# A change to a kernel

A Trainium2 kernel in raw Bass. Each change is traced through the code before it is run; then its result is given, and at the end why.

## The inputs

From the reference program:

~~~python
kernel_name = 'mk_flamingo_gated_d2_seqx_r8_421dc9'
~~~

The reference program's inputs, by name, type and shape:

~~~text
x: float32 [4, 256, 256]
ctx_1024: float32 [4, 256, 128]
mask_BxS2_bf1: bool [4, 256]
g_xattn: float32 [2]
g_ffn: float32 [2]
L0_xattn_in_proj_w: float32 [256, 128]
L0_xattn_conv_w: float32 [256, 1, 4]
L0_xattn_conv_b: float32 [256]
L0_xattn_x_proj_w: float32 [40, 256]
L0_xattn_dt_proj_w: float32 [256, 8]
L0_xattn_dt_proj_b: float32 [256]
L0_xattn_A_log: float32 [256, 16]
L0_xattn_D: float32 [256]
L0_ffn_gate_w: float32 [64, 256]
L0_ffn_wg: float32 [64, 256, 96]
L0_ffn_wu: float32 [64, 256, 96]
L0_ffn_wd: float32 [64, 96, 256]
L1_xattn_Wq: float32 [256, 2048]
L1_xattn_Wk: float32 [128, 1024]
L1_xattn_Wv: float32 [128, 1024]
L1_xattn_Wo: float32 [2048, 256]
L1_ffn_w1: float32 [1024, 256]
L1_ffn_b1: float32 [1024]
L1_ffn_ln_g: float32 [1024]
L1_ffn_ln_b: float32 [1024]
L1_ffn_w2: float32 [256, 1024]
L1_ffn_b2: float32 [256]
~~~

## The kernel

This version passes the check below. Parts that the changes do not touch are left out, as marked.

~~~python
from contextlib import ExitStack
import concourse.bass as bass
from concourse import mybir
ALU = mybir.AluOpType
ACT = mybir.ActivationFunctionType
AX = mybir.AxisListType
F32 = mybir.dt.float32
F32R = mybir.dt.float32r
BF16 = mybir.dt.bfloat16
I32 = mybir.dt.int32
U32 = mybir.dt.uint32
U8 = mybir.dt.uint8
P = 128
class Chain:
    def __init__(self, engine, sem):
        self.engine, self.sem, self.base, self.n = engine, sem, 0, 0
    def step(self, ins):
        self.n += 1
        ins.then_inc(self.sem, 1)
    def wait(self, back=0):
# ... lines 21 to 24 left out
B, L, H, DM = 4, 256, 256, 128
NT = B * L // P
NS, NCONV, DTR = 16, 4, 8
DT = H // P
E, K, CAP, I = 64, 8, 64, 96
SLOTS = E * CAP
NH, NKV, DH = 16, 8, 128
FI = 1024
FT = FI // P
EPS = 1e-5
MAGIC = 12582912.0
# ... lines 36 to 41 left out
def build_program(nc, t, out):
    with ExitStack() as ctx:
        mamba_scope = ExitStack()
        def sb(name, shape, dt=F32, scope=ctx):
            return scope.enter_context(nc.sbuf_tensor(name, shape, dt))
        def sem(name):
            return ctx.enter_context(nc.semaphore(name))
        ps = ctx.enter_context(nc.psum_tensor("ps", [P, 8, 512], F32))
# ... lines 50 to 55 left out
        before = sb("before", [P, P], BF16)
        mhalf = sb("mhalf", [P, 8])
# ... lines 58 to 63 left out
        tg = sb("tg", [P, 4])
        stats = sb("stats", [P, NT, 6])
        mv = sb("mv", [P, NT, 2])
# ... lines 67 to 77 left out
        ebuf = sb("ebuf", [P, 8 * H])
# ... lines 79 to 130 left out
        wmean = sb("wmean", [P, 2])
# ... lines 132 to 185 left out
        spare_act = sb("spare_act", [P, 2])
# ... lines 187 to 193 stand in the diff
        pinv = sb("pinv", [P, 2, 2])
# ... lines 195 to 199 left out
        hbuf = flat_a[:, 0:2 * FI].rearrange("p (a n) -> p a n", a=2)
        lng, lnb, b1v = (flat_a[:, k * FI:(k + 1) * FI] for k in (2, 3, 4))
        b2v = flat_b[:, 0:H]
        xq = flat_b[:, H:2 * H].bitcast(BF16)
        xqT = flat_b[:, 2 * H:3 * H].bitcast(BF16)
        hq = flat_b[:, 3 * H:7 * H].bitcast(BF16)
        hqT = flat_b[:, 7 * H:11 * H].bitcast(BF16)
        yb = flat_b[:, 11 * H:13 * H].rearrange("p (a n) -> p a n", a=2)
        xnT3 = [sb(f"xnT3_{k}", [P, 2, 2, L], F32R) for k in range(2)]
# ... lines 209 to 214 stand in the diff
        fms = sb("fms", [P, 2, 2])
        frm = sb("frm", [P, 2, 2])
        famax = sb("famax", [P, 2, 2])
        fqs = sb("fqs", [P, 2, 2])
# ... lines 219 to 224 stand in the diff
        d_zero, d_kv, d_qo, d_ffn = sem("d_zero"), sem("d_kv"), sem("d_qo"), sem("d_ffn")
        d_w = [sem(f"d_w{k}") for k in range(RING)]
        down_landed = ((d_ctx, 16), (d_mask, 16), (d_x, 16), (d_win, 32))
# ... lines 228 to 238 stand in the diff
        dtraw_done, sp_exp, sp_u, sp_ln, dt_ready = (sem("dtraw_done"), sem("sp_exp"), sem("sp_u"), sem("sp_ln"),
# ... lines 240 to 270 left out
        s_done, s_masked, p_exp, p_inv, p_ready = (sem("s_done"), sem("s_masked"), sem("p_exp"), sem("p_inv"),
                                                   sem("p_ready"))
        pT_in_psum, pT_ready = sem("pT_in_psum"), sem("pT_ready")
        av_done, o_hi, o_ready, o_added = sem("av_done"), sem("o_hi"), sem("o_ready"), sem("o_added")
        x3_ready = sem("x3_ready")
        f_var = [sem("f_var0"), sem("f_var1")]
        f_root = [sem("f_root0"), sem("f_root1")]
        f_q, f_qT_in_psum, f_qT, f_h_done = sem("f_q"), sem("f_qT_in_psum"), sem("f_qT"), sem("f_h_done")
        f_h, f_silu, f_hn, f_scaled = sem("f_h"), sem("f_silu"), sem("f_hn"), sem("f_scaled")
        f_act = sem("f_act")
# ... lines 281 to 287 stand in the diff
        block = ctx.enter_context(nc.Block())
        def wait_count(engine, s, n):
            if not isinstance(n, int) or n > 0:
                engine.wait_ge(s, n)
        def bank(k):
            return ps[:, k, :]
# ... lines 294 to 388 left out
        def _(pool):
# ... lines 390 to 489 left out
            def normalise(b, h):
# ... lines 491 to 493 left out
                nc.gpsimd.tensor_tensor(pn[:, h % 2], pr[:, h % 2],
                                        pinv[:, h % 2, :].unsqueeze(2).to_broadcast([P, 2, L]), ALU.mult)\
                    .then_inc(p_ready, 1)
            def root_of(b, which, k):
                src, dst = ((fve, frt), (fms, frm))[k]
# ... lines 499 to 504 stand in the diff
                nc.gpsimd.tensor_tensor(dst[:, which, k:k + 1], src[:, which, k:k + 1], mhalf[:, 0:1], ALU.pow)\
                    .then_inc(f_root[which], 1)
# ... lines 507 to 509 left out
            for slot in range(NH * B + 5):
# ... lines 511 to 513 left out
                if b + 1 < B:
# ... lines 515 to 537 left out
                    if h == 12:
# ... lines 539 to 555 stand in the diff
            tail_root(1, 1, 1)
        @block.scalar
        def _(act):
            chain = Chain(act, act_steps)
            A = nc.scalar.activation
            act.wait_ge(zeros_ready, 2)
# ... lines 562 to 568 left out
            A(winT[:, 0], bank(5).rearrange("p (k e) -> p k e", k=NCONV), ACT.Copy).then_inc(winT_ready, 1)
            act.wait_ge(d_small, 144)
            def gate_rows(hb):
                for c in range(4 * hb, 4 * hb + 4):
                    A(sz[:, c, :], x[:, c, :], ACT.Silu, scale=rstd[:, c:c + 1], bias=nmr[:, c:c + 1])
            for hb in range(2):
# ... lines 575 to 581 stand in the diff
                gate_rows(hb)
            act.wait_ge(xdbl_done, 2)
            xdbl = ps[:, 4:6, :].rearrange("p a b -> p (a b)")
            for rows in (slice(64, 128), slice(0, 32)):
                A(split[rows, :], xdbl[rows, :], ACT.Copy).then_inc(split_high, 1)
            A(tg[:], gates[:], ACT.Tanh).then_inc(tg_ready, 1)
            A(amat[:], alog[:], ACT.Exp).then_inc(a_exp, 1)
            for d in range(DT):
                act.wait_ge(dtraw_done, 2 * d + 2)
                chain.link(A(sp[2 * d][:], ps[:, 2 * d:2 * d + 2, :].rearrange("p a b -> p (a b)"), ACT.Abs,
                             bias=dtb[:, d:d + 1]))
# ... lines 593 to 712 left out
            def exps(b, h):
# ... lines 714 to 716 left out
                for tt in range(2):
                    last = A(pr[:, h % 2, tt, :], sneg[:, h % 2, tt, :], ACT.Exp, scale=-1.0,
                             bias=smin[:, h % 2, tt:tt + 1], accum_out=psum_[:, h % 2, tt:tt + 1])
# ... lines 720 to 725 left out
            def o_high(b, h):
                i = NH * b + h
                act.wait_ge(av_done, i + 1)
                wait_count(act, o_added, i - 1)
                A(oT[0][:, h % 2], bank(3 + 2 * (h % 2))[:, 0:L], ACT.Copy).then_inc(o_hi, 1)
            def preload(at, function):
                A(spare_act[:, at:at + 1], mhalf[:, 0:1], function)
            def turned(f):
                act.wait_ge(f_qT_in_psum, f + 1)
# ... lines 735 to 744 stand in the diff
                A(squared, hbuf[:, k, :], ACT.Square, bias=fmean[:, k:k + 1], accum_out=fdev[:, k:k + 1])\
                    .then_inc(f_act, 1)
            def squares(f, k):
                act.wait_ge(f_hn, 2 * f + k + 1)
                act.wait_ge(f_act, 6 * f + 4 + k)
                A(squared, hbuf[:, k, :], ACT.Square, accum_out=fsq[:, k:k + 1]).then_inc(f_act, 1)
            def turned_hidden(f, k):
                act.wait_ge(f_hqT_in_psum, 2 * f + k + 1)
                A(hqT[:, FI * k:FI * k + FI], bank(7 - 5 * k).bitcast(BF16), ACT.Copy).then_inc(f_hqT, 1)
# ... lines 754 to 785 stand in the diff
# ... lines 786 to 788 left out
            for slot in range(NH * B + 5):
# ... lines 790 to 824 left out
# ... lines 825 to 831 stand in the diff
                    if h == 14:
                        context_rows(b + 1)
                for f, at in feeds(slot):
# ... lines 835 to 843 left out
# ... lines 844 to 868 stand in the diff
            pe.wait_ge(d_ctx, 16)
            for k in range(2):
                for j in range(4):
                    last = pe.transpose(ps[:, k, P * j:P * j + P], ctx_tm[:, 4 * k + j, :], ident[:])
# ... lines 873 to 879 stand in the diff
            for hb in range(2):
# ... lines 881 to 887 stand in the diff
                    last = pe.matmul(bank(hb), winT[:, 0, k, :], ctxT[:, 2 * hb:2 * hb + 2, k:k + L],
                                     start=(k == 0), stop=(k == NCONV - 1))
                last.then_inc(conv_done, 1)
# ... lines 891 to 1219 left out
                last.then_inc(f_qT_in_psum, 1)
# ... lines 1221 to 1227 stand in the diff
                    for j in range(2):
                        last = pe.matmul(bank(7 - 5 * n), xqT[:, H * k + P * j:H * k + P * j + P],
# ... lines 1230 to 1246 left out
            def tail_turn_in(k):
# ... lines 1248 to 1251 left out
                                        xq[:, H * k + P * j:H * k + P * j + P], identb[:])
# ... lines 1253 to 1281 stand in the diff
                last.then_inc(f_y, 1)
# ... lines 1283 to 1327 left out
        def _(dve):
            V = nc.vector
            chain = Chain(dve, dve_steps)
            V.memset(zeros[:], 0.0).then_inc(zeros_ready, 1)
            V.memset(ctxT[:, :, 0:PAD], 0.0).then_inc(zeros_ready, 1)
            chain.step(V.memset(xpT[:], 0.0))
            chain.step(V.memset(split[32:64, :], 0.0))
# ... lines 1335 to 1343 stand in the diff
                between()
# ... lines 1345 to 1589 left out
            def gated(g):
                dve.wait_ge(sg_ready, g + 1)
                wait_count(dve, turned_h, g - 1)
                up = bank(2 + g % 2)[:, 0:4 * I].rearrange("p (q i) -> p q i", q=2)[:, :, I:2 * I]
                V.tensor_tensor(hg[:, g % 2], sg[:, g % 2], up, ALU.mult).then_inc(hg_ready, 1)
# ... lines 1595 to 1644 left out
            def hold(at):
                V.memset(spare[:, at:at + 1], 0.0)
# ... lines 1647 to 1700 left out
            def masked(b, h):
# ... lines 1702 to 1705 left out
                for tt in range(2):
                    last = V.tensor_tensor_reduce(sneg[:, h % 2, tt, :], ps[:, 1, L * tt:L * tt + L], mbias[:, b, :],
                                                  -(DH ** -0.5), 3e38, ALU.add, ALU.min,
                                                  accum_out=smin[:, h % 2, tt:tt + 1])
# ... lines 1710 to 1715 left out
            def o_low(b, h):
                i = NH * b + h
                dve.wait_ge(o_hi, i + 1)
                wait_count(dve, o_added, i - 1)
                low(oT[1][:, h % 2], bank(3 + 2 * (h % 2))[:, 0:L], oT[0][:, h % 2], o_ready)
            def add_attention(b):
# ... lines 1722 to 1727 stand in the diff
                    n[0] += 1
                    assert n[0] <= per
                    ins.then_inc(s, 1)
# ... lines 1731 to 1748 stand in the diff
                sync()
                hold(1)
# ... lines 1751 to 1773 stand in the diff
                step(last)
                sync()
                V.tensor_scalar(xq, xf.rearrange("p a h -> p (a h)"), MAGIC, None, ALU.subtract).then_inc(f_q, 1)
            def hidden(f, k):
                dve.wait_ge(f_h_done, 2 * f + k + 1)
                wait_count(dve, f_hq, 2 * f)
                dve.wait_ge(d_kv, 32 + 64)
                for n in range(2):
                    last = V.scalar_tensor_tensor(hbuf[:, k, 512 * n:512 * n + 512], bank(7 - 5 * n),
# ... lines 1783 to 1788 stand in the diff
            def variance(f):
                dve.wait_ge(f_act, 6 * f + 4)
                V.tensor_scalar(fve[:, 1, :], fdev[:], 1.0 / FI, EPS, ALU.mult, ALU.add).then_inc(f_var[1], 1)
            def centred(f, k):
                dve.wait_ge(f_act, 6 * f + 3 + k)
# ... lines 1794 to 1812 left out
            def scale_round(f, k):
                dve.wait_ge(f_back, 9 * f + 9)
                V.tensor_scalar(hbuf[:, k, :], hbuf[:, k, :], fqs[:, 1, k:k + 1], MAGIC, ALU.mult, ALU.add)\
                    .then_inc(f_scaled, 1)
                dve.wait_ge(f_scaled, 2 * f + k + 1)
                V.tensor_scalar(hq[:, FI * k:FI * k + FI], hbuf[:, k, :], MAGIC, None, ALU.subtract)\
                    .then_inc(f_hq, 1)
# ... lines 1820 to 1833 stand in the diff
                    ins.then_inc(s, 1)
                    tail_step[which] += 1
# ... lines 1836 to 1920 stand in the diff
                step, sync = tail_steps(1)
# ... lines 1922 to 1928 stand in the diff
                step, sync = tail_steps(1)
                dve.wait_ge(f_root[1], 2 * B - 2 + 2 + k + 1)
                dve.wait_ge(f_back, tail_at["l", k])
                tail_scales(step, sync, 1, k)
# ... lines 1933 to 1948 stand in the diff
# ... lines 1949 to 1953 left out
            chain.link(V.tensor_scalar(wmean[:], wmean[:], 1.0 / 127.0, None, ALU.mult))
# ... lines 1955 to 1961 stand in the diff
# ... lines 1962 to 1977 left out
                for f, at in feeds(slot):
                    if at == 5 and f < B - 2:
                        front_stats(f)
                    if at == 6:
# ... lines 1982 to 1987 stand in the diff
# ... lines 1988 to 2020 left out
# ... lines 2021 to 2028 stand in the diff
# ... lines 2029 to 2040 left out
                    if at == (19 if f < B - 2 else 17):
# ... lines 2042 to 2074 stand in the diff
            tail_rounded(0, 0)
            tail_rounded(0, 1)
# ... lines 2077 to 2082 stand in the diff
    import numpy as np
# ... lines 2084 to 2098 left out
~~~

## The check

Each version is built for the chip and then run in the instruction-level simulator with its race detector on. The run must end, and the outputs must be finite and agree with the reference within bounds. A version can fail by a data race, a semaphore race, a deadlock, NaN or inf, wrong values, a read of memory that it has not written, or a refusal by the build. The simulator fills memory that was never written with NaN and refuses most reads of bytes that still belong to an earlier tile.

## Change 1, to the kernel above

~~~diff
--- before.py
+++ after.py
@@ -187,7 +187,7 @@
         ve3 = sb("ve3", [P, 2])
         rstd3 = sb("rstd3", [P, 2])
         qT = [sb(f"qT{k}", [P, 2, L], F32R) for k in range(2)]
-        sneg = ebuf[:, 2 * H:6 * H].rearrange("p (a b l) -> p a b l", a=2, b=2)
+        sneg = ebuf[:, 0:4 * H].rearrange("p (a b l) -> p a b l", a=2, b=2)
         smin = sb("smin", [P, 2, 2])
         pr = sb("pr", [P, 2, 2, L])
         psum_ = sb("psum_", [P, 2, 2])
@@ -209,6 +209,8 @@
         cT = [sb(f"cT{k}", [P, 2, L], F32R) for k in range(2)]
         cS = sb("cS", [P, 2, 2, DM])
         squared = flat_a[:, 5 * FI:6 * FI]
+        tanhs = (squared, ebuf[:, 4 * H:8 * H])
+        middles = (ebuf[:, 0:4 * H], tanhs[1])
         xf = xn[:, 4:6, :]
         fve = sb("fve", [P, 2, 2])
         frt = sb("frt", [P, 2, 2])
@@ -219,6 +221,7 @@
         fback = sb("fback", [P, 2, 2])
         fsq = sb("fsq", [P, 2])
         fsum = sb("fsum", [P, 2])
+        fhalf = sb("fhalf", [P, 2, 2])
         fmean = sb("fmean", [P, 2])
         fdev = sb("fdev", [P, 2])
         d_ctx, d_mask, d_win, d_small, d_x = sem("d_ctx"), sem("d_mask"), sem("d_win"), sem("d_small"), sem("d_x")
@@ -228,11 +231,10 @@
         more_landed = (d_zero, 32)
         d_rows = sem("d_rows")
         consts_ready, zeros_ready = sem("consts_ready"), sem("zeros_ready")
-        wink_ready = sem("wink_ready")
         ctxT_in_psum, winT_in_psum, smallT_in_psum = sem("ctxT_in_psum"), sem("winT_in_psum"), sem("smallT_in_psum")
         ctxT_ready, winT_ready, smallT_ready = sem("ctxT_ready"), sem("winT_ready"), sem("smallT_ready")
         conv_done, u_ready = sem("conv_done"), sem("u_ready")
-        in_done, taps_done = sem("in_done"), sem("taps_done")
+        taps_done = sem("taps_done")
         xdbl_done, split_high = sem("xdbl_done"), sem("split_high")
         dtlow_ready, split_ready = sem("dtlow_ready"), sem("split_ready")
         sp_relu, du_ready = sem("sp_relu"), sem("du_ready")
@@ -281,7 +283,8 @@
         f_hq, f_hqT_in_psum, f_hqT, f_y, f_out = (sem("f_hq"), sem("f_hqT_in_psum"), sem("f_hqT"), sem("f_y"),
                                                   sem("f_out"))
         f_mean = sem("f_mean")
-        f_front, f_back, f_end = sem("f_front"), sem("f_back"), sem("f_end")
+        f_front, f_back = sem("f_front"), sem("f_back")
+        f_gated, f_rest, f_last = sem("f_gated"), sem("f_rest"), sem("f_last")
         comb_steps, ln_steps = sem("comb_steps"), sem("ln_steps")
         def feeds(slot):
             return [(f, slot - NH * (f + 1)) for f in range(B - 1) if 0 <= slot - NH * (f + 1) <= 27]
@@ -499,6 +502,18 @@
                 pool.wait_ge(f_var[which], 2 * b + k + 1)
                 nc.gpsimd.tensor_tensor(dst[:, which, :], src[:, which, :], mhalf[:, 0:2], ALU.pow)\
                     .then_inc(f_root[which], 1)
+            def root_front(f):
+                pool.wait_ge(f_var[0], f + 1)
+                nc.gpsimd.tensor_tensor(frt[:, 0, :], fve[:, 0, :], mhalf[:, 0:2], ALU.pow).then_inc(f_root[0], 1)
+            def tail_root_front(k):
+                pool.wait_ge(f_var[0], B + k)
+                nc.gpsimd.tensor_tensor(frt[:, 0, k:k + 1], fve[:, 0, k:k + 1], mhalf[:, 0:1], ALU.pow)\
+                    .then_inc(f_root[0], 1)
+            def rest_rows(f):
+                pool.wait_ge(f_gated, 2 * f + 1)
+                rows = x[:, 2 * f:2 * f + 2, :]
+                nc.gpsimd.tensor_tensor(rows, rows, b2v.unsqueeze(1).to_broadcast([P, 2, H]), ALU.add)\
+                    .then_inc(f_rest, 1)
             def tail_root(which, i, k):
                 src, dst = ((fve, frt), (fms, frm))[i]
                 pool.wait_ge(f_var[which], 2 * B - 2 + 2 * i + k + 1)
@@ -539,17 +554,16 @@
                         root3(b + 1)
                 for f, at in feeds(slot):
                     if at == 5:
-                        root_of(f, 0, 0)
-                    if at == (6 if f < B - 2 else 5):
-                        root_of(f, 0, 1)
+                        root_front(f)
+                    if at == (14 if f < B - 2 else 12):
+                        rest_rows(f)
                     if at == (15 if f < B - 2 else 14):
                         root_of(f, 1, 0)
                     if at == (17 if f < B - 2 else 19):
                         root_of(f, 1, 1)
-            tail_root(0, 0, 0)
-            tail_root(0, 0, 1)
-            tail_root(0, 1, 0)
-            tail_root(0, 1, 1)
+            tail_root_front(0)
+            tail_root_front(1)
+            rest_rows(B - 1)
             tail_root(1, 0, 0)
             tail_root(1, 0, 1)
             tail_root(1, 1, 0)
@@ -575,7 +589,7 @@
                 act.wait_ge(taps_done, hb + 1)
                 A(u[:, 1, 512 * hb:512 * hb + 512], du[:, 1, 512 * hb:512 * hb + 512], ACT.Silu,
                   bias=convb[:, 1:2]).then_inc(u_ready, 1)
-                act.wait_ge(conv_done, hb + 1)
+                act.wait_ge(conv_done, 2 + hb + 1)
                 A(u[:, 0, 512 * hb:512 * hb + 512], bank(hb), ACT.Silu, bias=convb[:, 0:1]).then_inc(u_ready, 1)
                 act.wait_ge(nmr_ready, 1)
                 act.wait_ge(rstd_ready, 1)
@@ -735,10 +749,11 @@
                 A(xqT, bank(2).bitcast(BF16)[:, 0:2 * H], ACT.Copy).then_inc(f_qT, 1)
             def silu(f, k):
                 act.wait_ge(f_h, 2 * f + k + 1)
-                A(hbuf[:, k, :], hbuf[:, k, :], ACT.Silu).then_inc(f_silu, 1)
+                wait_count(act, f_act, 6 * f)
+                A(tanhs[k], hbuf[:, k, :], ACT.Tanh, scale=0.5).then_inc(f_silu, 1)
             def gelu(f, k):
-                act.wait_ge(f_silu, 2 * f + k + 1)
-                A(hbuf[:, k, :], hbuf[:, k, :], ACT.Gelu, accum_out=fsum[:, k:k + 1]).then_inc(f_act, 1)
+                act.wait_ge(f_gated, 2 * f + k + 1)
+                A(hbuf[:, k, :], hbuf[:, k, :], ACT.Gelu, scale=0.5, accum_out=fsum[:, k:k + 1]).then_inc(f_act, 1)
             def deviations(f, k):
                 act.wait_ge(f_mean, f + 1)
                 act.wait_ge(f_act, 6 * f + 2 + k)
@@ -754,32 +769,31 @@
             def tail_turned(k):
                 act.wait_ge(f_qT_in_psum, B + k)
                 A(xqT[:, H * k:H * k + H], bank(k).bitcast(BF16)[:, 0:H], ACT.Copy).then_inc(f_qT, 1)
-            def tail_silu(k, n):
+            def tail_tanh(k, n):
                 act.wait_ge(f_h, 2 * B - 2 + 2 * k + n + 1)
+                act.wait_ge(f_act, 6 * B - 6)
+                A(tanhs[k][:, 512 * n:512 * n + 512], hbuf[:, k, 512 * n:512 * n + 512], ACT.Tanh, scale=0.5)\
+                    .then_inc(f_silu, 1)
+            def tail_gelu(k, n):
+                act.wait_ge(f_gated, 2 * B - 2 + 2 * k + n + 1)
                 part = hbuf[:, k, 512 * n:512 * n + 512]
-                A(part, part, ACT.Silu).then_inc(f_silu, 1)
-            def tail_gelu(k, n):
-                act.wait_ge(f_silu, 2 * B - 2 + 2 * k + n + 1)
-                part = hbuf[:, k, 512 * n:512 * n + 512]
-                A(part, part, ACT.Gelu).then_inc(f_act, 1)
-            def tail_gelu_whole():
-                act.wait_ge(f_silu, 2 * B + 2)
-                A(hbuf[:, 1, :], hbuf[:, 1, :], ACT.Gelu, accum_out=fsum[:, 1:2]).then_inc(f_act, 1)
-            def tail_deviation():
-                act.wait_ge(f_mean, B)
-                A(squared, hbuf[:, 1, :], ACT.Square, bias=fmean[:, 1:2], accum_out=fdev[:, 1:2]).then_inc(f_act, 1)
+                A(part, part, ACT.Gelu, scale=0.5, accum_out=fhalf[:, k, n:n + 1]).then_inc(f_act, 1)
+            def tail_deviation(k):
+                act.wait_ge(f_mean, B + k)
+                act.wait_ge(f_act, 6 * B - 6 + 3 * k + 2)
+                A(squared, hbuf[:, k, :], ACT.Square, bias=fmean[:, k:k + 1], accum_out=fdev[:, k:k + 1])\
+                    .then_inc(f_act, 1)
             def tail_squares(k):
                 act.wait_ge(f_hn, 2 * B - 2 + k + 1)
-                act.wait_ge(f_act, 6 * B - 2 + k)
+                act.wait_ge(f_act, 6 * B + k)
                 A(squared, hbuf[:, k, :], ACT.Square, accum_out=fsq[:, k:k + 1]).then_inc(f_act, 1)
-            def tail_rounded(k, n):
-                act.wait_ge(f_scaled, 2 * B - 2 + 2 * k + n + 1)
-                A(hq[:, FI * k + 512 * n:FI * k + 512 * n + 512], hbuf[:, k, 512 * n:512 * n + 512], ACT.Copy,
-                  bias=-MAGIC).then_inc(f_hq, 1)
-            def tail_turned_hidden(k, n):
-                act.wait_ge(f_hqT_in_psum, 2 * B - 2 + 2 * k + n + 1)
-                A(hqT[:, FI * k + 512 * n:FI * k + 512 * n + 512],
-                  bank((7 - 5 * n, 3 + n)[k]).bitcast(BF16)[:, 0:512], ACT.Copy).then_inc(f_hqT, 1)
+            def tail_rounded(n):
+                act.wait_ge(f_scaled, 2 * B - 2 + n + 1)
+                A(hq[:, 512 * n:512 * n + 512], hbuf[:, 0, 512 * n:512 * n + 512], ACT.Copy, bias=-MAGIC)\
+                    .then_inc(f_hq, 1)
+            def tail_turned_hidden(n):
+                act.wait_ge(f_hqT_in_psum, 2 * B - 2 + n + 1)
+                A(hqT[:, 512 * n:512 * n + 512], bank(5 - 3 * n).bitcast(BF16)[:, 0:512], ACT.Copy).then_inc(f_hqT, 1)
             preload(0, ACT.Exp)
             context_high(0)
             context_rows(0)
@@ -825,7 +839,7 @@
                 if slot < NH * B:
                     exps(b, h)
                 if slot == NH * B:
-                    preload(1, ACT.Silu)
+                    preload(1, ACT.Gelu)
                 if b + 1 < B:
                     if h == 13:
                         norm_high(b + 1)
@@ -844,25 +858,23 @@
                     if at == (17 if f < B - 2 else 15):
                         squares(f, 0)
             tail_turned(0)
+            tail_tanh(0, 0)
+            tail_tanh(0, 1)
             tail_turned(1)
-            tail_silu(0, 0)
-            tail_silu(0, 1)
-            tail_silu(1, 0)
-            tail_silu(1, 1)
             tail_gelu(0, 0)
             tail_gelu(0, 1)
-            tail_gelu_whole()
-            tail_deviation()
+            tail_deviation(0)
+            tail_tanh(1, 0)
+            tail_tanh(1, 1)
+            tail_gelu(1, 0)
+            tail_gelu(1, 1)
+            tail_deviation(1)
             tail_squares(0)
             tail_squares(1)
-            tail_rounded(0, 0)
-            tail_rounded(0, 1)
-            tail_turned_hidden(0, 0)
-            tail_turned_hidden(0, 1)
-            tail_rounded(1, 0)
-            tail_rounded(1, 1)
-            tail_turned_hidden(1, 0)
-            tail_turned_hidden(1, 1)
+            tail_rounded(0)
+            tail_rounded(1)
+            tail_turned_hidden(0)
+            tail_turned_hidden(1)
         @block.tensor
         def _(pe):
             pe.wait_ge(consts_ready, 1)
@@ -873,7 +885,7 @@
                 last.then_inc(ctxT_in_psum, 1)
             pe.wait_ge(d_win, 32)
             pe.transpose(ps[:, 4, 0:P], win[:, 1, :], ident[:]).then_inc(winT_in_psum, 1)
-            pe.wait_ge(wink_ready, 1)
+            pe.wait_ge(zeros_ready, 3)
             for k in range(NCONV):
                 last = pe.transpose(ps[:, 5, P * k:P * k + P], wink[:, 0, k, :], ident[:])
             last.then_inc(winT_in_psum, 1)
@@ -881,7 +893,7 @@
                 pe.wait_ge(ctxT_ready, hb + 1)
                 pe.wait_ge(winT_ready, 1)
                 pe.matmul(bank(2 + hb), winT[:, 1, 0, :], ctxT[:, 2 * hb:2 * hb + 2, PAD:], start=True, stop=True)\
-                    .then_inc(in_done, 1)
+                    .then_inc(conv_done, 1)
             def conv(hb):
                 pe.wait_ge(winT_ready, 2)
                 for k in range(NCONV):
@@ -1221,7 +1233,7 @@
             def into(f, k):
                 if k == 0:
                     pe.wait_ge(f_qT, f + 1)
-                    wait_count(pe, f_end, f)
+                    wait_count(pe, f_out, f)
                 else:
                     pe.wait_ge(f_h, 2 * f + 1)
                 for n in range(2):
@@ -1253,29 +1265,32 @@
                 last.then_inc(f_qT_in_psum, 1)
             def tail_into(k):
                 pe.wait_ge(f_qT, B + k)
-                if k == 0:
-                    pe.wait_ge(f_end, B - 1)
-                else:
+                pe.wait_ge(o_ready, NH * B)
+                if k == 1:
                     pe.wait_ge(pT_ready, NH * B)
-                    pe.wait_ge(o_ready, NH * B)
                 for n in range(2):
                     for j in range(2):
-                        last = pe.matmul(bank((7 - 5 * n, 3 + n)[k]), xqT[:, H * k + P * j:H * k + P * j + P],
+                        last = pe.matmul(bank((5 - 3 * n, 3 + n)[k]), xqT[:, H * k + P * j:H * k + P * j + P],
                                          w1T[:, j, 512 * n:512 * n + 512], start=(j == 0), stop=(j == 1))
                     last.then_inc(f_h_done, 1)
             def tail_turn_hidden(k, n):
-                pe.wait_ge(f_hq, 2 * B - 2 + 2 * k + n + 1)
+                if k == 0:
+                    pe.wait_ge(f_hq, 2 * B - 2 + n + 1)
+                else:
+                    pe.wait_ge(f_last, n + 1)
                 pe.wait_ge(f_h, 2 * B - 2 + 2 * k + n + 1)
                 for j in range(FT // 2):
                     at = FI * k + 512 * n + P * j
-                    last = pe.transpose(bank((7 - 5 * n, 3 + n)[k]).bitcast(BF16)[:, P * j:P * j + P],
+                    last = pe.transpose(bank((5 - 3 * n, 3 + n)[k]).bitcast(BF16)[:, P * j:P * j + P],
                                         hq[:, at:at + P], identb[:])
                 last.then_inc(f_hqT_in_psum, 1)
             def tail_out(k):
-                pe.wait_ge((o_ready, x3_ready)[k], (NH * B, B)[k])
+                pe.wait_ge((o_ready, x3_ready)[k], (NH * B, B + 1)[k])
                 for j in range(FT):
-                    if j % (FT // 2) == 0:
-                        pe.wait_ge(f_hqT, 2 * B - 2 + 2 * k + j // (FT // 2) + 1)
+                    if j % (FT // 2) == 0 and k == 0:
+                        pe.wait_ge(f_hqT, 2 * B - 2 + j // (FT // 2) + 1)
+                    elif j % (FT // 2) == 0:
+                        pe.wait_ge(f_last, 2 + j // (FT // 2) + 1)
                     at = FI * k + P * j
                     last = pe.matmul(ps[:, 5 + k, 0:H], hqT[:, at:at + P], w2T[:, j, :],
                                      start=(j == 0), stop=(j == FT - 1))
@@ -1335,9 +1350,9 @@
             dve.wait_ge(d_win, 32)
             for k in range(NCONV):
                 last = V.tensor_scalar(wink[:, 0, k, :], win[:, 0, :], convw[:, 0, k:k + 1], None, ALU.mult)
-            last.then_inc(wink_ready, 1)
+            last.then_inc(zeros_ready, 1)
             def taps(hb, between):
-                dve.wait_ge(in_done, hb + 1)
+                dve.wait_ge(conv_done, hb + 1)
                 found = bank(2 + hb).rearrange("p (b l) -> p b l", b=2)
                 total = du[:, 1, 512 * hb:512 * hb + 512].rearrange("p (b l) -> p b l", b=2)
                 chain.link(V.tensor_scalar(total, found, convw[:, 1, PAD:PAD + 1], None, ALU.mult))
@@ -1722,6 +1737,11 @@
                 dve.wait_ge(o_added, NH * b + NH)
                 pair = x[:, 2 * b:2 * b + 2, :].rearrange("p a h -> p (a h)")
                 V.scalar_tensor_tensor(pair, bank(6), tg[:, 1:2], pair, ALU.mult, ALU.add).then_inc(x3_ready, 1)
+            def tail_add(k):
+                dve.wait_ge(o_added, NH * B)
+                row = x[:, 2 * B - 2 + k, :]
+                V.scalar_tensor_tensor(row, ps[:, 6, H * k:H * k + H], tg[:, 1:2], row, ALU.mult, ALU.add)\
+                    .then_inc(x3_ready, 1)
             def steps_of(s, per, b, done=0):
                 n = [done]
                 def step(ins):
@@ -1731,18 +1751,25 @@
                 def sync():
                     dve.wait_ge(s, per * b + n[0])
                 return step, sync
+            def back_scaled(step, w, some):
+                if w:
+                    step(V.tensor_scalar(fback[:, 1, some], famax[:, 1, some], wmean[:, 1:2], tg[:, 3:4],
+                                         ALU.mult, ALU.mult))
+                else:
+                    step(V.tensor_scalar(fback[:, 0, some], famax[:, 0, some], wmean[:, 0:1], None, ALU.mult))
             def scales(step, sync, w):
-                step(V.tensor_tensor(famax[:, w, :], famax[:, w, :], frm[:, w, :], ALU.mult))
+                root = (frt[:, 0, :], frm[:, 1, :])[w]
+                step(V.tensor_tensor(famax[:, w, :], famax[:, w, :], root, ALU.mult))
                 sync()
                 step(V.tensor_scalar(famax[:, w, :], famax[:, w, :], 1e-5, None, ALU.max))
                 sync()
                 step(V.reciprocal(fqs[:, w, :], famax[:, w, :]))
-                step(V.tensor_scalar(fback[:, w, :], famax[:, w, :], wmean[:, w:w + 1], None, ALU.mult))
+                back_scaled(step, w, slice(0, 2))
                 sync()
-                step(V.scalar_tensor_tensor(fqs[:, w, :], fqs[:, w, :], 127.0, frm[:, w, :], ALU.mult, ALU.mult))
+                step(V.scalar_tensor_tensor(fqs[:, w, :], fqs[:, w, :], 127.0, root, ALU.mult, ALU.mult))
                 sync()
             def front_stats(f):
-                step, sync = steps_of(f_front, 15, f)
+                step, sync = steps_of(f_front, 13, f)
                 dve.wait_ge(x3_ready, f + 1)
                 for k in range(2):
                     step(V.bn_stats(stats[:, 2 + k, :], x[:, 2 * f + k, :]))
@@ -1751,23 +1778,18 @@
                 for k in range(2):
                     step(V.bn_aggr(mv[:, 2 + k, :], stats[:, 2 + k, :]))
                 sync()
-                V.tensor_scalar(fve[:, 0, :], mv[:, 2:4, 1], EPS, None, ALU.add).then_inc(f_var[0], 1)
+                V.tensor_scalar(fve[:, 0, :], mv[:, 2:4, 1], 1.0 + EPS, EPS * EPS, ALU.mult, ALU.add)\
+                    .then_inc(f_var[0], 1)
             def front_norm(f):
-                step, sync = steps_of(f_front, 15, f, 4)
-                dve.wait_ge(f_root[0], 2 * f + 1)
+                step, sync = steps_of(f_front, 13, f, 4)
                 for k in range(2):
-                    step(V.tensor_scalar(xf[:, k, :], x[:, 2 * f + k, :], mv[:, 2 + k, 0:1], frt[:, 0, k:k + 1],
-                                         ALU.subtract, ALU.mult))
-                step(V.tensor_tensor(fms[:, 0, :], mv[:, 2:4, 1], frt[:, 0, :], ALU.mult))
+                    step(V.tensor_scalar(xf[:, k, :], x[:, 2 * f + k, :], mv[:, 2 + k, 0:1], None, ALU.subtract))
                 sync()
-                step(V.tensor_tensor(fms[:, 0, :], fms[:, 0, :], frt[:, 0, :], ALU.mult))
-                sync()
-                V.tensor_scalar(fms[:, 0, :], fms[:, 0, :], EPS, None, ALU.add).then_inc(f_var[0], 1)
                 step(V.tensor_reduce(famax[:, 0, :], xf, AX.X, ALU.max, apply_absolute_value=True))
             def front_round(f):
-                step, sync = steps_of(f_front, 15, f, 9)
+                step, sync = steps_of(f_front, 13, f, 7)
                 sync()
-                dve.wait_ge(f_root[0], 2 * f + 2)
+                dve.wait_ge(f_root[0], f + 1)
                 scales(step, sync, 0)
                 for k in range(2):
                     last = V.tensor_scalar(xf[:, k, :], xf[:, k, :], fqs[:, 0, k:k + 1], MAGIC, ALU.mult, ALU.add)
@@ -1783,6 +1805,10 @@
                                                   fback[:, 0, k:k + 1], b1v[:, 512 * n:512 * n + 512],
                                                   ALU.mult, ALU.add)
                 last.then_inc(f_h, 1)
+            def gated(f, k):
+                dve.wait_ge(f_silu, 2 * f + k + 1)
+                V.scalar_tensor_tensor(hbuf[:, k, :], tanhs[k], 1.0, hbuf[:, k, :], ALU.add, ALU.mult)\
+                    .then_inc(f_gated, 1)
             def middle(f):
                 dve.wait_ge(f_act, 6 * f + 2)
                 V.tensor_scalar(fmean[:], fsum[:], -1.0 / FI, None, ALU.mult).then_inc(f_mean, 1)
@@ -1820,14 +1846,12 @@
             def finish(f):
                 dve.wait_ge(f_y, f + 1)
                 wait_count(dve, d_out, 16 * f)
+                dve.wait_ge(f_rest, f + 1)
                 for k in range(2):
-                    last = V.scalar_tensor_tensor(yb[:, k, :], ps[:, 7, H * k:H * k + H], fback[:, 1, k:k + 1], b2v,
-                                                  ALU.mult, ALU.add)
-                last.then_inc(f_end, 1)
-                dve.wait_ge(f_end, f + 1)
-                V.scalar_tensor_tensor(yb, yb, tg[:, 3:4], x[:, 2 * f:2 * f + 2, :], ALU.mult, ALU.add)\
-                    .then_inc(f_out, 1)
-            tail_step = [15 * (B - 1), 9 * (B - 1)]
+                    last = V.scalar_tensor_tensor(yb[:, k, :], ps[:, 7, H * k:H * k + H], fback[:, 1, k:k + 1],
+                                                  x[:, 2 * f + k, :], ALU.mult, ALU.add)
+                last.then_inc(f_out, 1)
+            tail_step = [13 * (B - 1), 9 * (B - 1)]
             def tail_steps(which):
                 s = (f_front, f_back)[which]
                 def step(ins):
@@ -1836,85 +1860,72 @@
                 def sync():
                     dve.wait_ge(s, tail_step[which])
                 return step, sync
+            tail_at = {}
             def tail_scales(step, sync, w, k):
                 a, one = famax[:, w, k:k + 1], slice(k, k + 1)
-                step(V.tensor_tensor(a, a, frm[:, w, one], ALU.mult))
-                sync()
-                step(V.tensor_scalar(a, a, 1e-5, None, ALU.max))
+                root = (frt[:, 0, one], frm[:, 1, one])[w]
+                step(V.tensor_scalar(a, a, root, 1e-5, ALU.mult, ALU.max))
                 sync()
                 step(V.reciprocal(fqs[:, w, one], a))
-                step(V.tensor_scalar(fback[:, w, one], a, wmean[:, w:w + 1], None, ALU.mult))
                 sync()
-                step(V.scalar_tensor_tensor(fqs[:, w, one], fqs[:, w, one], 127.0, frm[:, w, one], ALU.mult, ALU.mult))
+                step(V.scalar_tensor_tensor(fqs[:, w, one], fqs[:, w, one], 127.0, root, ALU.mult, ALU.mult))
                 sync()
             def tail_stats(k):
                 step, sync = tail_steps(0)
-                dve.wait_ge(x3_ready, B)
+                dve.wait_ge(x3_ready, B + k)
                 step(V.bn_stats(stats[:, 2 + k, :], x[:, 2 * B - 2 + k, :]))
                 sync()
                 hold(1)
                 step(V.bn_aggr(mv[:, 2 + k, :], stats[:, 2 + k, :]))
                 sync()
-                V.tensor_scalar(fve[:, 0, k:k + 1], mv[:, 2 + k, 1:2], EPS, None, ALU.add).then_inc(f_var[0], 1)
+                V.tensor_scalar(fve[:, 0, k:k + 1], mv[:, 2 + k, 1:2], 1.0 + EPS, EPS * EPS, ALU.mult, ALU.add)\
+                    .then_inc(f_var[0], 1)
             def tail_norm(k):
                 step, sync = tail_steps(0)
-                dve.wait_ge(f_root[0], 2 * B - 2 + k + 1)
-                one = slice(k, k + 1)
-                step(V.tensor_tensor(fms[:, 0, one], mv[:, 2 + k, 1:2], frt[:, 0, one], ALU.mult))
-                V.tensor_scalar(xf[:, k, :], x[:, 2 * B - 2 + k, :], mv[:, 2 + k, 0:1], frt[:, 0, one],
-                                ALU.subtract, ALU.mult).then_inc(f_front, 1)
-                dve.wait_ge(f_front, tail_step[0])
-                tail_step[0] += 1
-                step(V.tensor_tensor(fms[:, 0, one], fms[:, 0, one], frt[:, 0, one], ALU.mult))
+                step(V.tensor_scalar(xf[:, k, :], x[:, 2 * B - 2 + k, :], mv[:, 2 + k, 0:1], None, ALU.subtract))
                 sync()
-                V.tensor_scalar(fms[:, 0, one], fms[:, 0, one], EPS, None, ALU.add).then_inc(f_var[0], 1)
-                step(V.tensor_reduce(famax[:, 0, one], xf[:, k, :], AX.X, ALU.max, apply_absolute_value=True))
+                step(V.tensor_reduce(famax[:, 0, k:k + 1], xf[:, k, :], AX.X, ALU.max, apply_absolute_value=True))
+                tail_at["x", k] = tail_step[0]
             def tail_round(k):
                 step, sync = tail_steps(0)
-                sync()
-                dve.wait_ge(f_root[0], 2 * B - 2 + 2 + k + 1)
+                dve.wait_ge(f_front, tail_at["x", k])
+                dve.wait_ge(f_root[0], B + k)
                 tail_scales(step, sync, 0, k)
                 step(V.tensor_scalar(xf[:, k, :], xf[:, k, :], fqs[:, 0, k:k + 1], MAGIC, ALU.mult, ALU.add))
+                back_scaled(step, 0, slice(k, k + 1))
                 sync()
                 V.tensor_scalar(xq[:, H * k:H * k + H], xf[:, k, :], MAGIC, None, ALU.subtract).then_inc(f_q, 1)
             def tail_hidden(k, n):
                 dve.wait_ge(f_h_done, 2 * B - 2 + 2 * k + n + 1)
                 dve.wait_ge(f_hq, 2 * B - 2)
-                V.scalar_tensor_tensor(hbuf[:, k, 512 * n:512 * n + 512], bank((7 - 5 * n, 3 + n)[k]),
+                V.scalar_tensor_tensor(hbuf[:, k, 512 * n:512 * n + 512], bank((5 - 3 * n, 3 + n)[k]),
                                        fback[:, 0, k:k + 1], b1v[:, 512 * n:512 * n + 512],
                                        ALU.mult, ALU.add).then_inc(f_h, 1)
-            def tail_parts(n):
+            def tail_gated(k, n):
+                dve.wait_ge(f_silu, 2 * B - 2 + 2 * k + n + 1)
+                part = hbuf[:, k, 512 * n:512 * n + 512]
+                V.scalar_tensor_tensor(part, tanhs[k][:, 512 * n:512 * n + 512], 1.0, part, ALU.add, ALU.mult)\
+                    .then_inc(f_gated, 1)
+            def tail_middle(k):
+                dve.wait_ge(f_act, 6 * B - 6 + 3 * k + 2)
                 step, sync = tail_steps(1)
-                dve.wait_ge(f_act, 6 * B - 6 + n + 1)
-                step(V.bn_stats(stats[:, 4 + n, :], hbuf[:, 0, 512 * n:512 * n + 512]))
-                tail_at["p"] = tail_step[1]
+                step(V.tensor_tensor(fsum[:, k:k + 1], fhalf[:, k, 0:1], fhalf[:, k, 1:2], ALU.add))
+                sync()
+                V.tensor_scalar(fmean[:, k:k + 1], fsum[:, k:k + 1], -1.0 / FI, None, ALU.mult).then_inc(f_mean, 1)
             def tail_variance(k):
-                if k == 0:
-                    step, sync = tail_steps(1)
-                    dve.wait_ge(f_back, tail_at["p"])
-                    hold(1)
-                    step(V.bn_aggr(mv[:, 4, :], stats[:, 4:6, :].rearrange("p a s -> p (a s)")))
-                    sync()
-                    V.tensor_scalar(fve[:, 1, 0:1], mv[:, 4, 1:2], EPS, None, ALU.add).then_inc(f_var[1], 1)
-                else:
-                    dve.wait_ge(f_act, 6 * B - 2)
-                    V.tensor_scalar(fve[:, 1, 1:2], fdev[:, 1:2], 1.0 / FI, EPS, ALU.mult, ALU.add)                        .then_inc(f_var[1], 1)
-            def tail_middle():
-                dve.wait_ge(f_act, 6 * B - 3)
-                V.tensor_scalar(fmean[:, 1:2], fsum[:, 1:2], -1.0 / FI, None, ALU.mult).then_inc(f_mean, 1)
-            tail_at = {}
+                dve.wait_ge(f_act, 6 * B - 6 + 3 * k + 3)
+                V.tensor_scalar(fve[:, 1, k:k + 1], fdev[:, k:k + 1], 1.0 / FI, EPS, ALU.mult, ALU.add)\
+                    .then_inc(f_var[1], 1)
             def tail_centred(k):
                 step, sync = tail_steps(1)
-                if k == 0:
-                    step(V.scalar_tensor_tensor(hbuf[:, 0, :], hbuf[:, 0, :], mv[:, 4, 0:1], lng, ALU.subtract, ALU.mult))
-                else:
-                    dve.wait_ge(f_act, 6 * B - 2)
-                    step(V.scalar_tensor_tensor(hbuf[:, 1, :], hbuf[:, 1, :], fmean[:, 1:2], lng, ALU.add, ALU.mult))
+                dve.wait_ge(f_mean, B + k)
+                dve.wait_ge(p_exp, NH * B)
+                step(V.scalar_tensor_tensor(middles[k], hbuf[:, k, :], fmean[:, k:k + 1], lng, ALU.add, ALU.mult))
                 tail_at["c", k] = tail_step[1]
             def tail_normal(k):
                 dve.wait_ge(f_root[1], 2 * B - 2 + k + 1)
                 dve.wait_ge(f_back, tail_at["c", k])
-                V.scalar_tensor_tensor(hbuf[:, k, :], hbuf[:, k, :], frt[:, 1, k:k + 1], lnb,
+                V.scalar_tensor_tensor(hbuf[:, k, :], middles[k], frt[:, 1, k:k + 1], lnb,
                                        ALU.mult, ALU.add).then_inc(f_hn, 1)
             def tail_largest(k):
                 dve.wait_ge(f_hn, 2 * B - 2 + k + 1)
@@ -1922,7 +1933,7 @@
                 step(V.tensor_reduce(famax[:, 1, k:k + 1], hbuf[:, k, :], AX.X, ALU.max, apply_absolute_value=True))
                 tail_at["l", k] = tail_step[1]
             def tail_mean_square(k):
-                dve.wait_ge(f_act, 6 * B - 2 + k + 1)
+                dve.wait_ge(f_act, 6 * B + k + 1)
                 V.tensor_scalar(fms[:, 1, k:k + 1], fsq[:, k:k + 1], 1.0 / FI, EPS, ALU.mult, ALU.add)\
                     .then_inc(f_var[1], 1)
             def tail_scaled(k):
@@ -1933,16 +1944,28 @@
                 tail_at["s", k] = tail_step[1]
             def tail_rounded(k, n):
                 dve.wait_ge(f_back, tail_at["s", k])
+                dve.wait_ge(f_act, 6 * B + k + 1)
                 part = hbuf[:, k, 512 * n:512 * n + 512]
                 V.tensor_scalar(part, part, fqs[:, 1, k:k + 1], MAGIC, ALU.mult, ALU.add).then_inc(f_scaled, 1)
+            def tail_whole(n):
+                dve.wait_ge(f_scaled, 2 * B + n + 1)
+                V.tensor_scalar(hq[:, FI + 512 * n:FI + 512 * n + 512], hbuf[:, 1, 512 * n:512 * n + 512], MAGIC, None,
+                                ALU.subtract).then_inc(f_last, 1)
+            def tail_backs():
+                step, sync = tail_steps(1)
+                for k in range(2):
+                    back_scaled(step, 1, slice(k, k + 1))
+                sync()
+            def tail_turned_hidden(n):
+                dve.wait_ge(f_hqT_in_psum, 2 * B + n + 1)
+                V.tensor_copy(hqT[:, FI + 512 * n:FI + 512 * n + 512], bank(3 + n).bitcast(BF16)[:, 0:512])\
+                    .then_inc(f_last, 1)
             def tail_finish(k):
                 dve.wait_ge(f_y, B + k)
+                dve.wait_ge(f_rest, B)
                 dve.wait_ge(d_out, 16 * (B - 1))
-                V.scalar_tensor_tensor(yb[:, k, :], ps[:, 5 + k, 0:H], fback[:, 1, k:k + 1], b2v,
-                                       ALU.mult, ALU.add).then_inc(f_end, 1)
-                dve.wait_ge(f_end, B + k)
-                V.scalar_tensor_tensor(yb[:, k, :], yb[:, k, :], tg[:, 3:4], x[:, 2 * B - 2 + k, :], ALU.mult, ALU.add)\
-                    .then_inc(f_out, 1)
+                V.scalar_tensor_tensor(yb[:, k, :], ps[:, 5 + k, 0:H], fback[:, 1, k:k + 1], x[:, 2 * B - 2 + k, :],
+                                       ALU.mult, ALU.add).then_inc(f_out, 1)
             dve.wait_ge(mask_ready, 1)
             for cc in range(2):
                 add_experts(0, cc)
@@ -1955,7 +1978,7 @@
             for slot in range(NH * B + 12):
                 b, h = divmod(slot, NH)
                 more = b + 1 < B
-                if h == 5 and 0 < b <= B:
+                if h == 5 and 0 < b < B:
                     add_attention(b - 1)
                 if 1 <= slot <= NH * B:
                     inverse((slot - 1) // NH, (slot - 1) % NH)
@@ -1982,6 +2005,10 @@
                         front_norm(f)
                     if at == 9 and f == B - 2:
                         hidden(f, 0)
+                    if at == 13 and f < B - 2:
+                        gated(f, 1)
+                    if at == 11 and f == B - 2:
+                        gated(f, 1)
                     if at == 15 and f == B - 2:
                         variance(f)
                     if at == (16 if f < B - 2 else 14):
@@ -2021,8 +2048,13 @@
                 for f, at in feeds(slot):
                     if at == 5 and f == B - 2:
                         front_stats(f)
+                    if at == 5 and f == 0:
+                        dve.wait_ge(d_kv, 32 + 64)
+                        V.tensor_scalar(b2v, b2v, tg[:, 3:4], None, ALU.mult)
                     if at == 7:
                         front_round(f)
+                    if at == (12 if f < B - 2 else 10):
+                        gated(f, 0)
                     if at == 10 and f < B - 2:
                         hidden(f, 0)
                     if at == (11 if f < B - 2 else 9):
@@ -2042,33 +2074,35 @@
                         scale_round(f, 0)
                     if at == 19 and f < B - 2:
                         scale_round(f, 1)
-                    if at == (22 if f < B - 2 else 27):
+                    if at == 22 and f < B - 2:
                         finish(f)
-                if slot == NH * B + 7:
-                    tail_stats(0)
-                    tail_stats(1)
-                if slot == NH * B + 8:
-                    tail_norm(0)
-                if slot == NH * B + 10:
-                    tail_norm(1)
-                if slot == NH * B + 11:
-                    tail_round(0)
-            tail_round(1)
+            tail_add(0)
+            tail_stats(0)
+            tail_norm(0)
+            tail_add(1)
+            tail_round(0)
+            tail_stats(1)
+            tail_norm(1)
             tail_hidden(0, 0)
             tail_hidden(0, 1)
+            tail_round(1)
+            tail_gated(0, 0)
+            tail_gated(0, 1)
+            finish(B - 2)
             tail_hidden(1, 0)
             tail_hidden(1, 1)
-            tail_parts(0)
-            tail_parts(1)
+            tail_middle(0)
+            tail_centred(0)
+            tail_gated(1, 0)
+            tail_gated(1, 1)
             tail_variance(0)
-            tail_middle()
-            tail_centred(0)
             tail_normal(0)
+            tail_middle(1)
+            tail_centred(1)
             tail_variance(1)
-            tail_centred(1)
-            tail_normal(1)
             tail_largest(0)
             tail_mean_square(0)
+            tail_normal(1)
             tail_largest(1)
             tail_mean_square(1)
             tail_scaled(0)
@@ -2077,6 +2111,11 @@
             tail_scaled(1)
             tail_rounded(1, 0)
             tail_rounded(1, 1)
+            tail_whole(0)
+            tail_whole(1)
+            tail_backs()
+            tail_turned_hidden(0)
+            tail_turned_hidden(1)
             tail_finish(0)
             tail_finish(1)
 def kernel(**inputs):
~~~

### Trace

1. The diff in order.
- `sneg` moves from `ebuf[2H:6H]` to `ebuf[0:4H]`. New `tanhs` is `squared` and `ebuf[4H:8H]`; `middles` is `ebuf[0:4H]` and `tanhs[1]`; `fhalf` is added.
- Semaphores `wink_ready`, `in_done` and `f_end` go; `f_gated`, `f_rest` and `f_last` come.
- Pool: `root_front`, `tail_root_front` and `rest_rows` (x += b2v).
- ACT: Silu becomes Tanh with scale 0.5 into `tanhs`; Gelu gets scale 0.5; the tail is reordered.
- PE: `zeros_ready` 3, `conv_done`, `f_out`; tail banks for row 0 change from 7,2 to 5,2.
- DVE: `tail_add`, `back_scaled`, one root instead of two, `gated`, a one-step `finish`, in-place scaling of `b2v`, and a new tail order.

2. Algebra. Silu(h) = 0.5·h·(1+tanh(h/2)). `gated` makes (tanh+1)·h and Gelu applies scale 0.5, so the value is kept. Two roots gave 1/sqrt(var+EPS) · 1/sqrt(var/(var+EPS)+EPS), which is 1/sqrt(var(1+EPS)+EPS²). The new `fve` line holds exactly that. `front_norm` now only subtracts the mean, and `famax` and `fqs` multiply by `frt`. Output: `fback[:,1]` carries `tg[:,3:4]` and `b2v` is scaled once, at f==0, so y·tg3 + b2·tg3 + x matches.

3. Merged semaphores. `zeros_ready` gets two memset increments and then the `wink` one. All are on DVE, so 3 means `wink` among the printed increments. `conv_done`: both in-projection matmuls issue before `conv`, giving 1 and 2; conv gives 3 and 4. The taps wait for hb+1, ACT for `2 + hb + 1`. TensorE completes matmuls in program order, as the Trainium skill's tensor engine page states, so these counts are unambiguous. Three names out and three in leaves the semaphore total equal.

4. Front counts. `front_stats` makes 2+2=4 steps and `front_norm` 2+1 gives 7. `scales` has five and `step(last)` one: 13, equal to `steps_of(f_front, 13, ...)`. `f_var[0]` reaches f+1, then 4 and 5 in the tail; the pool waits for B+k = 4, 5. `f_root[0]` matches likewise.

5. Is `b2v` raced by the pool, given that its scaling has no increment? It runs in slot 21 on DVE after `d_kv` 96. `rest_rows(0)` in slot 30 waits for `f_gated` 1, raised by `gated(0,0)` in slot 28. VectorE is a strict FIFO and a later op starts after the earlier pipe empties unless it is overlapped; here many waited ops (`front_round`'s syncs) stand between. The wait closes it.

6. `rest_rows(f)` writes x rows 2f, 2f+1. Their readers `bn_stats` and the subtraction are synced before `gated(f,0)`. For f=3 the pool waits for 7, which is `tail_gated(0,0)`, after `tail_norm(1)` and its sync. `finish` waits for `f_rest` f+1, the tail for B=4, and four increments exist. The operands are all SBUF, legal for GpSimd.

7. `tanhs[0]` shares `squared`. `silu(f,0)` waits for `f_act` 6f, so the earlier squares are done. `deviations` write it after both Gelus, which wait for `f_gated`, so `gated` has read it. Middle trip f=1: 6, then 8. `tanhs[1]` is disjoint from the new `sneg` (0:4H against 4H:8H). `middles[0]` overlaps `sneg`; `p_exp` 64 in `tail_centred` covers its last read.

8. Tail `f_act` from 18: Gelu(0,·) 19, 20; deviation(0) 21; Gelu(1,·) 22, 23; deviation(1) 24; squares 25, 26. Waits: `tail_middle` 20, 23; `tail_variance` 21, 24; `tail_squares` 24, 25; `tail_mean_square` 25, 26. All agree. `f_mean` gets three in the loop, then 4 and 5, equal to B+k. `tail_normal(k)` overwrites `hbuf` only after `f_root[1]` 7 or 8, which rests on `tail_variance(k)`, hence on the deviation's read.

9. `f_back` from 27: middle(0) 28, centred(0) 29, middle(1) 30, centred(1) 31, largest 32, 33, then scales by three. `tail_at` records those of centred, largest and scales. `f_scaled` is 7, 8 for row 0 and 9, 10 for row 1, matching `2 * B + n + 1`. `f_last` is 1, 2 from `tail_whole` and 3, 4 from the copies; PE waits for the same numbers. `f_hqT_in_psum` 9, 10 is met.

10. Banks. `tail_into(0)` writes 5 and 2. Bank 5 is the odd-head attention output, freed by `o_ready` 64, which follows `o_hi`. Bank 2's last copy precedes `tail_turned(0)` on ACT, which `f_qT` 4 covers. `finish(B-2)` may still read bank 7, now untouched by the tail. `tail_out(0)` reuses bank 5 after `f_hqT` 7, the copy out of it. `tail_out(1)` writes bank 6 after `x3_ready` 5, both `tail_add` reads. `add_attention` runs for b=0..2 (3), and then `tail_add` makes 4 and 5.

11. Can the tail deadlock? DVE stands at `tail_hidden(0,0)` for PE's `tail_into(0)`, before `tail_round(1)` raises `f_q` for row 1. If PE issued `tail_turn_in(1)` before `tail_into(0)`, both would wait for ever. PE's call order is left out and unchanged, so the printed lines do not show that. With rows taken in turn: into(0) → hidden(0) → tanh(0) on ACT → round(1) → turned(1) → into(1) → hidden(1) → tanh(1) → gated(1). Each link precedes its need. `finish(B-2)` needs `f_y` 3 and `f_rest` 3; the latter comes from pool slot 60 after `gated(2,0)` in slot 58. The pool's last loop root is in slot 67 of 69.

12. In the loop, ACT's `gelu(f,0)` now waits for DVE's slot-12 `gated`; its slot is left out. Other users of `ebuf[0:2H]` and `ebuf[6H:8H]`, and any other waiter on `conv_done`, are left out as well. No fault follows from printed lines.

13. Operands: `tensor_scalar` with two F32 pointer scalars is legal; the DVE copy from PSUM reads bf16, allowed for reads, and writes SBUF. `scalar_tensor_tensor` in `finish` has one PSUM tensor input.

14. Forecast: no fault is found, and the version should pass. The riskiest new access is `middles[0]` over `sneg`, closed by `dve.wait_ge(p_exp, NH * B)`. The remaining doubt lies in the unseen PE tail order and the unseen users of `ebuf`.

Verdict before the run: it passes the check (chance of passing: 77 in 100).

### Result

The version passed the check. It also gave the right result on a Trainium2 chip.

## Why change 1 passed

A near version failed with a semaphore race:

~~~text
SemaphoreRace: DVE (I-8223) increments semaphore 243:f_hq from 8 to 9 and is not ordered after PE (I-5733)'s wait for it >= 7, which can be met by Activation (I-2365) (incremented it to 7) and also by this update: on hardware the wait may pass after either.
~~~

From that version to this one:

~~~diff
--- before.py
+++ after.py
@@ -285,5 +285,5 @@
         f_mean = sem("f_mean")
         f_front, f_back = sem("f_front"), sem("f_back")
-        f_gated, f_rest = sem("f_gated"), sem("f_rest")
+        f_gated, f_rest, f_last = sem("f_gated"), sem("f_rest"), sem("f_last")
         comb_steps, ln_steps = sem("comb_steps"), sem("ln_steps")
         def feeds(slot):
@@ -1275,5 +1275,8 @@
                     last.then_inc(f_h_done, 1)
             def tail_turn_hidden(k, n):
-                pe.wait_ge(f_hq, 2 * B - 2 + 2 * k + n + 1)
+                if k == 0:
+                    pe.wait_ge(f_hq, 2 * B - 2 + n + 1)
+                else:
+                    pe.wait_ge(f_last, n + 1)
                 pe.wait_ge(f_h, 2 * B - 2 + 2 * k + n + 1)
                 for j in range(FT // 2):
@@ -1285,6 +1288,8 @@
                 pe.wait_ge((o_ready, x3_ready)[k], (NH * B, B + 1)[k])
                 for j in range(FT):
-                    if j % (FT // 2) == 0:
-                        pe.wait_ge(f_hqT, 2 * B - 2 + 2 * k + j // (FT // 2) + 1)
+                    if j % (FT // 2) == 0 and k == 0:
+                        pe.wait_ge(f_hqT, 2 * B - 2 + j // (FT // 2) + 1)
+                    elif j % (FT // 2) == 0:
+                        pe.wait_ge(f_last, 2 + j // (FT // 2) + 1)
                     at = FI * k + P * j
                     last = pe.matmul(ps[:, 5 + k, 0:H], hqT[:, at:at + P], w2T[:, j, :],
@@ -1946,5 +1951,5 @@
                 dve.wait_ge(f_scaled, 2 * B + n + 1)
                 V.tensor_scalar(hq[:, FI + 512 * n:FI + 512 * n + 512], hbuf[:, 1, 512 * n:512 * n + 512], MAGIC, None,
-                                ALU.subtract).then_inc(f_hq, 1)
+                                ALU.subtract).then_inc(f_last, 1)
             def tail_backs():
                 step, sync = tail_steps(1)
@@ -1955,5 +1960,5 @@
                 dve.wait_ge(f_hqT_in_psum, 2 * B + n + 1)
                 V.tensor_copy(hqT[:, FI + 512 * n:FI + 512 * n + 512], bank(3 + n).bitcast(BF16)[:, 0:512])\
-                    .then_inc(f_hqT, 1)
+                    .then_inc(f_last, 1)
             def tail_finish(k):
                 dve.wait_ge(f_y, B + k)
~~~

The riskiest part is splitting the hidden rounding between two engines. Row 0 is rounded on ACT: `tail_rounded(n)` raises `f_hq` to 7 and 8. Row 1 is rounded on DVE by `tail_whole(n)`.

In the near version `tail_whole` also raised `f_hq`, to 9 and 10. It waits only for `f_scaled` 9 or 10, which DVE itself raises, so nothing holds it behind ACT's rounding or PE's wait. The message says PE's wait for `f_hq` >= 7 can be met by Activation's increment and also by DVE's 8-to-9 one. On hardware (not run) a DVE increment could stand in for ACT's, and PE could transpose row 0 of `hq` before it is written. The rule, for a `>=` wait and increments of 1 as here: an increment that a wait did not count must be ordered after the wait, or after the increments that the wait counted.

Here `.then_inc(f_last, 1)` keeps DVE off both `f_hq` and `f_hqT` in the tail; in the loop DVE's `scale_round` still raises `f_hq`, up to 6. In the tail `f_hq` rises only from ACT. `f_last` rises only from DVE, in queue order: 1, 2 from `tail_whole`, 3, 4 from `tail_turned_hidden`. PE waits for `n + 1` and for `2 + j // (FT // 2) + 1`, the same four values. Merging onto `conv_done` and `zeros_ready` is sound for the same reason: the printed increments of each come from one engine.

The trace in hindsight. The forecast was right. Step 9 came nearest: it matched `f_last` 1 to 4 with PE's waits. It never asked which engine raises `f_hq` and `f_hqT`, the question the near version fails on, so the decisive risk was closed by counts alone. Step 3 named the single engine behind `zeros_ready` but did not apply that test to the tail.

Step 7 rests on the left-out increment of `p_exp`, step 10 on the left-out place of bank 2's last copy, step 11 on PE's left-out call order, and step 12 on other left-out users. The simulator pass settles these doubts for the build and the detector: no deadlock, and no race reported on `ebuf` or the banks. The separate chip run settles only that its output was right.

To carry over. When part of a job moves to another engine, list for each semaphore it raises which engines now increment it, and check for every wait that each increment it does not count is ordered after the wait or after the increments it counts on; matching totals do not show this.
